# A change to a kernel

A Trainium2 kernel in raw Bass. Each change is traced through the code before it is run; then its result is given, and at the end why.

## The inputs

From the reference program:

~~~python
kernel_name = 'mk_xattn_ffn_d2_seqx_r4_1a9d7b'
~~~

The reference program's inputs, by name, type and shape:

~~~text
x: float32 [4, 512, 512]
ctx_1024: float32 [4, 512, 256]
L0_xattn_in_proj_w: float32 [512, 256]
L0_xattn_conv_w: float32 [512, 4]
L0_xattn_conv_b: float32 [512]
L0_xattn_x_proj_w: float32 [48, 512]
L0_xattn_dt_proj_w: float32 [512, 16]
L0_xattn_dt_proj_b: float32 [512]
L0_xattn_A_log: float32 [512, 16]
L0_xattn_D: float32 [512]
L0_ffn_gate_weight: float32 [64, 512]
L0_ffn_gate_up_proj: float32 [64, 384, 512]
L0_ffn_down_proj: float32 [64, 512, 192]
L0_ffn_similarity: float32 [64, 64]
L1_xattn_Wq: float32 [512, 2048]
L1_xattn_Wk: float32 [256, 2048]
L1_xattn_Wv: float32 [256, 2048]
L1_xattn_Wo: float32 [2048, 512]
L1_xattn_gq: float32 [128]
L1_xattn_gk: float32 [128]
L1_ffn_w1: float32 [2048, 512]
L1_ffn_w2: float32 [512, 2048]
~~~

## The kernel

This version passes the check below. Parts that the changes do not touch are left out, as marked.

~~~python
import concourse.bass as bass
from concourse import mybir
from contextlib import ExitStack
FP32 = mybir.dt.float32
F32R = mybir.dt.float32r
BF16 = mybir.dt.bfloat16
I32 = mybir.dt.int32
U32 = mybir.dt.uint32
ALU = mybir.AluOpType
ACT = mybir.ActivationFunctionType
AX = mybir.AxisListType
P = 128
BATCH, SEQ, DM = 4, 512, 512
ST = SEQ // P
NT = BATCH * ST
EPS = 1e-5
CD = 256
KC = CD // P
DI = 512
EC = DI // P
DS = 16
DR = 16
TAPS = 4
G = 2
NG = DS // G
NE, TOPK, SELK, THRESH = 64, 8, 4, 0.5
FI = 192
KD = DM // P
WS = 4
MAXT = BATCH * SEQ * TOPK // P + NE
MINT = BATCH * SEQ * TOPK // P
FILLS, FILL, FILL_Y = BATCH * NG // 2 - 1, 14, 5
# ... lines 33 to 39 stand in the diff
FN = DM * DF // P
MAGIC = 1.5 * 2.0 ** 23
QMAX = 127.0
def ds1(i):
    return bass.ds(i, 1)
def pool_waits(pool, c, sem, value):
    pool.wait_ge(sem, value).then_inc(c.pool_passed, 1)
def wait(eng, sem, value):
    if not isinstance(value, int) or value > 0:
        eng.wait_ge(sem, value)
def words(x):
    return x.bitcast(FP32)
def kv_step(s):
    return s // (ST * ST), s // ST % ST, s % ST
def kv_product(pe, out, m, s):
    b, t, hg = kv_step(s)
    n = 0
    for k in range(KC):
        for x, w in ((0, 0), (0, 1), (1, 0)):
            mm = pe.matmul(out, m.ctx_t[:, b, x, k, t * P:(t + 1) * P], m.w_kv[w][:, k, hg * DM:(hg + 1) * DM],
                           start=n == 0, stop=n == 3 * KC - 1)
            n += 1
# ... lines 62 to 67 stand in the diff
    def __init__(self, nc, ctx):
        self.nc, self.ctx = nc, ctx
    def sb(self, name, shape, dt=FP32):
        return self.ctx.enter_context(self.nc.sbuf_tensor(name, shape, dt))
    def ps(self, name, shape, dt=FP32):
        return self.ctx.enter_context(self.nc.psum_tensor(name, shape, dt))
    def sem(self, name):
        return self.nc.alloc_semaphore(name)
def make_constants(nc, c):
    const_made = c.const_made
    with nc.Block() as block:
        @block.gpsimd
        def _(pool):
            pool.memset(c.ident[:, :], 0.0).then_inc(const_made, 1)
            pool.memset(c.power[:, :], -0.5)
            pool.wait_ge(const_made, 1)
            pool.affine_select(out=c.ident[:, :], in_=c.ident[:, :], compare_op=ALU.not_equal, fill=1.0,
                               base=0, pattern=[[-1, P]], channel_multiplier=1).then_inc(const_made, 1)
def norm_statistics(nc, c, tag, loads=(), first=0):
    with ExitStack() as ctx:
        p = Pipe(nc, ctx)
        block = ctx.enter_context(nc.Block())
        bn6, bn2 = p.sb(f"{tag}_bn6", [P, NT, 6]), p.sb(f"{tag}_bn2", [P, NT, 2])
        vare = p.sb(f"{tag}_vare", [P, NT])
        stats_made, aggregated = p.sem(f"{tag}_stats_made"), p.sem(f"{tag}_aggregated")
        eps_added, rooted = p.sem(f"{tag}_eps_added"), p.sem(f"{tag}_rooted")
        @block.sync
        def _(sp):
            for out, in_, sem in loads:
                sp.dma_start(out, in_).then_inc(sem, 16)
        @block.vector
        def _(dve):
            with dve.Fori(first, NT) as t:
                dve.bn_stats(bn6[:, ds1(t), :].rearrange("p a b -> p (a b)"),
                             c.X[:, ds1(t), :].rearrange("p a b -> p (a b)")).then_inc(stats_made, 1)
            dve.wait_ge(stats_made, NT - first)
            for t in range(first, NT):
                aggr = dve.bn_aggr(bn2[:, t, :], bn6[:, t, :])
            aggr.then_inc(aggregated, 1)
            dve.wait_ge(aggregated, 1)
            dve.tensor_scalar(out=vare[:, first:NT], in0=bn2[:, first:NT, 1], scalar1=EPS, scalar2=None,
                              op0=ALU.add).then_inc(eps_added, 1)
            dve.wait_ge(rooted, 1)
            dve.scalar_tensor_tensor(out=c.nbias[:, first:NT], in0=bn2[:, first:NT, 0], scalar=-1.0, in1=c.rstd[:, first:NT],
                                     op0=ALU.mult, op1=ALU.mult)
        @block.gpsimd
        def _(pool):
            pool.wait_ge(eps_added, 1)
            pool.tensor_tensor(out=c.rstd[:, first:NT], in0=vare[:, first:NT], in1=c.power[:, first:NT],
                               op=ALU.pow).then_inc(rooted, 1)
def state_space(nc, c, m, d):
    with ExitStack() as ctx:
        p = Pipe(nc, ctx)
        block = ctx.enter_context(nc.Block())
        STEPS = EC * NG
        PAIR = 2 * NG
        GROUPS = BATCH * STEPS // 2
        BR = 3
        w_in = p.sb("w_in", [P, KC, DI])
        w_x = p.sb("w_x", [P, EC, DR + 2 * DS])
        w_dt = p.sb("w_dt", [DR, DI])
        conv_w = p.sb("conv_w", [P, EC, TAPS])
        conv_b, dt_b, d_skip = p.sb("conv_b", [P, EC]), p.sb("dt_b", [P, EC]), p.sb("d_skip", [P, EC])
        a_log, a_neg = p.sb("a_log", [P, EC * DS]), p.sb("a_neg", [P, EC * DS])
        d_diag, minus = p.sb("d_diag", [P, EC, P]), p.sb("minus", [P, P])
        zero2, zeros = p.sb("zero2", [P, 2]), p.sb("zeros", [P, DM])
        conv_diag = p.sb("conv_diag", [P, EC * TAPS, P])
        ctx_t = p.sb("ctx_t", [P, 2, KC, SEQ])
        x_pad = p.sb("x_pad", [P, EC, SEQ + TAPS - 1])
        dbc = p.sb("dbc", [DR + 2 * DS, SEQ])
        pos, mag, den = p.sb("pos", [P, EC, SEQ]), p.sb("mag", [P, EC, SEQ]), p.sb("den", [P, EC, SEQ])
        u, delta, du = p.sb("u", [P, 2, EC, SEQ]), p.sb("delta", [P, 2, EC, SEQ]), p.sb("du", [P, 2, EC, SEQ])
        bn6, bn2, vare = p.sb("n0_bn6", [P, NT, 6]), p.sb("n0_bn2", [P, NT, 2]), p.sb("n0_vare", [P, NT])
        bc = p.sb("bc", [P, BR, 2, G, SEQ])
        b_u = p.sb("b_u", [P, 2, G, SEQ])
        state, c_state = p.sb("state", [P, 2, G * SEQ]), p.sb("c_state", [P, 2, G, SEQ])
        gate, gated = p.sb("gate", [P, EC, SEQ]), p.sb("gated", [P, 2, SEQ])
        decay = [p.ps(f"ps_decay{i}", [P, G * SEQ]) for i in range(2)]
        ps_y = [p.ps(f"ps_y{i}", [P, SEQ]) for i in range(2)]
        bank = [p.ps(f"ps_a{i}", [P, SEQ]) for i in range(2)]
# ... lines 148 to 230 left out
        def _(pe):
            def project(b, ec, out):
                pe.wait_ge(ctx_loaded[b % 2], b // 2 * 16 + 16)
                for k in range(KC):
                    mm = pe.matmul(out[:, :], w_in[:, k, ec * P:(ec + 1) * P], ctx_t[:, b % 2, k, :],
                                   start=k == 0, stop=k == KC - 1)
# ... lines 237 to 678 left out
def router_logits(nc, c, m, d):
    with ExitStack() as ctx:
# ... lines 681 to 692 left out
        pieces = [(m.raw_wv[:, k, :], [m.w_kv[h][:, k, :] for h in range(2)], m.wv_here) for k in range(KC)]
# ... lines 694 to 738 left out
                if t >= LAG:
                    act.wait_ge(logits_made, t - LAG + 1)
                    act.activation(m.logits[:, t - LAG, :], ps_l[(t - LAG) % 2][:, :], ACT.Copy)\
                        .then_inc(logits_kept, 1)
                if t >= 2 and t % 2 == 0 and t // 2 - 1 < len(pieces):
                    high(*pieces[t // 2 - 1])
def route(nc, c, m, d):
    with ExitStack() as ctx:
        p = Pipe(nc, ctx)
        block = ctx.enter_context(nc.Block())
        iota_e = p.sb("iota_e", [P, NT, NE])
        tile_no = p.sb("tile_no", [P, 2])
        expert_no = p.sb("expert_no", [NE, 1])
        ones = p.sb("ones", [P, P], BF16)
        before = p.sb("before", [P, P], BF16)
        line1 = p.sb("line1", [P, NE])
        most, total = p.sb("most", [P, NT]), p.sb("total", [P, NT])
        top = p.sb("top", [P, NT, TOPK])
        idx = p.sb("idx", [P, NT, TOPK], U32)
        idx_f = p.sb("idx_f", [P, NT, TOPK])
        chosen = p.sb("chosen", [P, TOPK, NT, NE], BF16)
        tmp = p.sb("tmp", [P, NT, NE])
        first = p.sb("first", [P, NT, NE], BF16)
        primary, second = p.sb("primary", [P, NT, NE], BF16), p.sb("second", [P, NT, NE], BF16)
        ahead = p.sb("ahead", [P, NT + 1, NE], BF16)
        mask, cand = p.sb("mask", [NE, NE]), p.sb("cand", [NE, NE])
        best8, best_i = p.sb("best8", [NE, 8]), p.sb("best_i", [NE, 8], U32)
        r1, r2 = p.sb("r1", [NE, 1]), p.sb("r2", [NE, 1])
        map_col, map_b = p.sb("map_col", [NE, 1]), p.sb("map_b", [NE, P])
        map_row = p.sb("map_row", [P, NE])
        cnt_i, tiles = p.sb("cnt_i", [P, NE], I32), p.sb("tiles", [P, NE])
        end, base = p.sb("end", [P, NE]), p.sb("base", [P, NE])
        row_of = p.sb("row_of", [P, NT, NE])
        pos_f = p.sb("pos_f", [P, TOPK, NT])
        lt = p.sb("lt", [P, 2, NE])
        te = p.sb("te", [P, 2])
        te_row, packed = p.sb("te_row", [1, 2 * P]), p.sb("packed", [1, P])
        ps_count, ps_fcount, ps_scount = (p.ps(x, [P, DM]) for x in ("ps_count", "ps_fcount", "ps_scount"))
        ps_first, ps_map = ps_count[:, 0:NE], ps_count[:, NE:2 * NE]
        ps_fc, ps_cnt = ps_fcount[0:NE, 0:1], ps_fcount[:, NE:2 * NE]
        ps_sc, ps_te = ps_scount[0:NE, 0:1], ps_scount[0:1, 2 * P:4 * P]
        ps_row = [p.ps(f"ps_row{i}", [P, NT * NE // 2]) for i in range(2)]
        consts, dve_step, exp_done = p.sem("consts"), p.sem("dve_step"), p.sem("exp_done")
        shifted, chosen_made, counted = p.sem("shifted"), p.sem("chosen_made"), p.sem("counted")
        mapped, map_spread, all_made = p.sem("mapped"), p.sem("map_spread"), p.sem("all_made")
        rows_made, te_made, te_turned = p.sem("rows_made"), p.sem("te_made"), p.sem("te_turned")
        diag_set, pos_made = p.sem("diag_set"), p.sem("row_pos_made")
        H = NT // 2
        VB = 3
        v_out = [p.sb(f"kv_v{i}", [P, DM]) for i in range(VB)]
        ps_v = [p.ps(f"ps_kv{i}", [P, DM]) for i in range(VB)]
        v_made, v_kept = p.sem("kv_v_made"), p.sem("kv_v_kept")
        v_stored = [p.sem(f"kv_v_stored{i}") for i in range(VB)]
        @block.sync
        def _(sp):
            sp.dma_start(m.raw_wk[:, :, :], d["w_k"].rearrange("(k p) n -> p k n", p=P)).then_inc(m.wk_here, 16)
            for s in range(KVS):
                b, t, hg = kv_step(s)
                sp.wait_ge(v_kept, s + 1)
                sp.dma_start(m.v_dram[b, t, hg, :, :], v_out[s % VB][:, :]).then_inc(v_stored[s % VB], 16)
            for i in range(VB):
                sp.wait_ge(v_stored[i], 16 * len(range(i, KVS, VB)))
        @block.gpsimd
        def _(pool):
            pool.memset(before[:, :], 1.0).then_inc(diag_set, 1)
            pool.iota(iota_e[:, :, :], pattern=[[0, NT], [1, NE]], base=0, channel_multiplier=0,
                      allow_small_or_imprecise_dtypes=True)
            pool.iota(tile_no[:, :], pattern=[[P, 2]], base=0, channel_multiplier=1,
                      allow_small_or_imprecise_dtypes=True)
            pool.iota(expert_no[:, :], pattern=[[0, 1]], base=0, channel_multiplier=1,
                      allow_small_or_imprecise_dtypes=True)
            pool.memset(ones[:, :], 1.0)
            pool.memset(line1[:, :], 1.0)
            pool.memset(ahead[:, 0, :], 0.0)
            pool.wait_ge(diag_set, 1)
            pool.affine_select(out=before[:, :], in_=before[:, :], compare_op=ALU.is_gt, fill=0.0,
                               base=0, pattern=[[1, P]], channel_multiplier=-1)
            pool.wait_ge(m.sim_loaded, 16)
            pool.affine_select(out=m.sim[:, :], in_=m.sim[:, :], compare_op=ALU.not_equal, fill=1.0,
                               base=0, pattern=[[-1, NE]], channel_multiplier=1).then_inc(consts, 1)
            for n in range(EARLY):
                if n % NT == 0:
                    pool_waits(pool, c, pos_made, n // NT + 1)
                send(pool, m, n).then_inc(m.sent, 16)
        @block.scalar
        def _(act):
            act.wait_ge(shifted, 1)
            act.activation(m.logits[:, :, :], m.logits[:, :, :], ACT.Exp).then_inc(exp_done, 1)
            for s in range(KVS):
                act.wait_ge(v_made, s + 1)
                if s >= VB:
                    act.wait_ge(v_stored[s % VB], 16 * (s // VB))
                act.activation(v_out[s % VB][:, :], ps_v[s % VB][:, :], ACT.Copy).then_inc(v_kept, 1)
        @block.vector
        def _(dve):
            n = [0]
            def link(ins):
                n[0] += 1
                ins.then_inc(dve_step, 1)
                dve.wait_ge(dve_step, n[0])
            def spread(x, last=NE):
                return x.rearrange("p (a b) -> p a b", b=1).broadcast_to([x.shape[0], x.shape[1], last])
            link(dve.tensor_reduce(most[:, :], m.logits[:, :, :], AX.X, ALU.max))
            dve.tensor_tensor(out=m.logits[:, :, :], in0=m.logits[:, :, :], in1=spread(most[:, :]),
                              op=ALU.subtract).then_inc(shifted, 1)
            dve.wait_ge(exp_done, 1)
            link(dve.tensor_reduce(total[:, :], m.logits[:, :, :], AX.X, ALU.add))
            link(dve.reciprocal(total[:, :], total[:, :]))
            link(dve.tensor_tensor(out=m.logits[:, :, :], in0=m.logits[:, :, :], in1=spread(total[:, :]),
                                   op=ALU.mult))
            for t in range(NT):
                mx = dve.max(top[:, t, :], m.logits[:, t, :])
            link(mx)
            for t in range(NT):
                mi = dve.max_index(idx[:, t, :], top[:, t, :], m.logits[:, t, :])
            link(mi)
            link(dve.tensor_reduce(total[:, :], top[:, :, :], AX.X, ALU.add))
            link(dve.tensor_scalar(out=total[:, :], in0=total[:, :], scalar1=1e-12, scalar2=None, op0=ALU.max))
            link(dve.reciprocal(total[:, :], total[:, :]))
            link(dve.tensor_tensor(out=m.weight[:, :, :], in0=top[:, :, :], in1=spread(total[:, :], TOPK),
                                   op=ALU.mult))
            link(dve.tensor_copy(idx_f[:, :, :], idx[:, :, :]))
            dve.wait_ge(consts, 1)
            def one_hot(k):
                return dve.tensor_tensor(out=chosen[:, k, :, :], in0=spread(idx_f[:, :, k]),
                                         in1=iota_e[:, :, :], op=ALU.is_equal)
            for k in range(TOPK):
                oh = one_hot(k)
            link(oh)
            def add(out, a, b):
                return dve.tensor_tensor(out=out, in0=a, in1=b, op=ALU.add)
            for out, k0 in ((primary, 0), (second, SELK)):
                link(add(out[:, :, :], chosen[:, k0, :, :], chosen[:, k0 + 1, :, :]))
                link(add(out[:, :, :], out[:, :, :], chosen[:, k0 + 2, :, :]))
                link(add(out[:, :, :], out[:, :, :], chosen[:, k0 + 3, :, :]))
            dve.sem_inc(chosen_made, 1)
            dve.wait_ge(counted, 1)
            link(dve.tensor_scalar(out=mask[:, :], in0=ps_first[0:NE, :], scalar1=1.0, scalar2=None,
                                   op0=ALU.min))
            link(dve.tensor_tensor(out=cand[:, :], in0=m.sim[:, :], in1=mask[:, :], op=ALU.mult))
            link(dve.tensor_scalar(out=mask[:, :], in0=mask[:, :], scalar1=-1.0, scalar2=1e30,
                                   op0=ALU.add, op1=ALU.mult))
            link(add(cand[:, :], cand[:, :], mask[:, :]))
            link(dve.max(best8[:, :], cand[:, :]))
            link(dve.max_index(best_i[:, :], best8[:, :], cand[:, :]))
            link(dve.tensor_copy(map_col[:, :], best_i[:, 0:1]))
            link(dve.tensor_scalar(out=r1[:, :], in0=ps_fc[:, :], scalar1=0.0, scalar2=None, op0=ALU.is_equal))
            link(dve.tensor_scalar(out=r2[:, :], in0=ps_sc[:, :], scalar1=0.0, scalar2=None, op0=ALU.is_gt))
            link(dve.tensor_tensor(out=r1[:, :], in0=r1[:, :], in1=r2[:, :], op=ALU.mult))
            link(dve.tensor_scalar(out=r2[:, :], in0=best8[:, 0:1], scalar1=THRESH, scalar2=None, op0=ALU.is_ge))
            link(dve.tensor_tensor(out=r1[:, :], in0=r1[:, :], in1=r2[:, :], op=ALU.mult))
            link(dve.tensor_tensor(out=map_col[:, :], in0=map_col[:, :], in1=expert_no[:, :], op=ALU.subtract))
            link(dve.tensor_tensor(out=map_col[:, :], in0=map_col[:, :], in1=r1[:, :], op=ALU.mult))
            link(add(map_col[:, :], map_col[:, :], expert_no[:, :]))
            dve.tensor_copy(map_b[:, :], map_col[:, :].broadcast_to([NE, P])).then_inc(mapped, 1)
            dve.wait_ge(map_spread, 1)
            link(dve.tensor_copy(map_row[:, :], ps_map[:, :]))
            map_all = map_row[:, :].rearrange("p (a e) -> p a e", a=1).broadcast_to([P, NT, NE])
            for k in range(SELK, TOPK):
                link(dve.tensor_tensor(out=tmp[:, :, :], in0=chosen[:, k, :, :], in1=map_all, op=ALU.mult))
                link(dve.tensor_reduce(idx_f[:, :, k], tmp[:, :, :], AX.X, ALU.add))
                link(one_hot(k))
            link(add(first[:, :, :], primary[:, :, :], chosen[:, SELK, :, :]))
            for k in range(SELK + 1, TOPK):
                link(add(first[:, :, :], first[:, :, :], chosen[:, k, :, :]))
            for t in range(NT):
                link(add(ahead[:, t + 1, :], ahead[:, t, :], first[:, t, :]))
# ... lines 906 to 925 left out
            for k in range(TOPK):
# ... lines 927 to 932 left out
                elif SELK <= k < TOPK - 1:
# ... lines 934 to 947 left out
                              scalar2=None, op0=ALU.logical_shift_right)
        @block.tensor
        def _(pe):
            def values(s0, s1):
                for s in range(s0, s1):
                    wait(pe, v_kept, s - VB + 1)
                    kv_product(pe, ps_v[s % VB][:, :], m, s).then_inc(v_made, 1)
            values(0, 16)
            pe.wait_ge(consts, 1)
            pe.wait_ge(chosen_made, 1)
            for t in range(NT):
                st = dict(start=t == 0, stop=t == NT - 1)
                pe.matmul(ps_first[:, :], ones[:, :], primary[:, t, :], **st)
                pe.matmul(ps_fc[:, :], primary[:, t, :], ones[:, 0:1], **st)
                mm = pe.matmul(ps_sc[:, :], second[:, t, :], ones[:, 0:1], **st)
            mm.then_inc(counted, 1)
            values(16, 18)
            pe.wait_ge(mapped, 1)
            pe.matmul(ps_map[:, :], map_b[:, :], c.ident[0:NE, 0:NE], start=True, stop=True).then_inc(map_spread, 1)
            values(18, 33)
            pe.wait_ge(all_made, 1)
            for h in range(2):
                pe.matmul(ps_row[h][:, :], before[:, :],
                          first[:, h * H:(h + 1) * H, :].rearrange("p t e -> p (t e)"), start=True, stop=False)
                pe.matmul(ps_row[h][:, :], ones[:, :],
                          ahead[:, h * H:(h + 1) * H, :].rearrange("p t e -> p (t e)"), start=False, stop=True)
            pe.matmul(ps_cnt[:, :], ones[:, :], ahead[:, NT, :], start=True, stop=True).then_inc(rows_made, 1)
            values(33, 37)
            pe.wait_ge(te_made, 1)
            for h in range(2):
                mm = pe.matmul(ps_te[:, h * P:(h + 1) * P], te[:, h:h + 1], c.ident[:, :], start=True, stop=True)
            mm.then_inc(te_turned, 1)
            values(37, KVS)
def dispatch(nc, c, m, d):
    with ExitStack() as ctx:
        p = Pipe(nc, ctx)
        block = ctx.enter_context(nc.Block())
        KB = 8
        G4, NG4 = ST, BATCH
        raw = m.raw_wk
        g_q, g_k, gain = p.sb("g_q", [P, 1]), p.sb("g_k", [P, 1]), p.sb("gain", [P, 1])
        sq = p.sb("kv_sq", [P, G4, DM])
        ssum, rs = p.sb("kv_ssum", [P, 2, NH]), p.sb("kv_rs", [P, 2, NH])
        half, slope = p.sb("kv_half", [P, NH], I32), p.sb("kv_slope", [P, NH])
        k_n = p.sb("kv_kn", [P, G4, DM])
        k_out = p.sb("kv_k", [P, G4, DM])
        ps_k = [p.ps(f"ps_kk{i}", [P, DM]) for i in range(KB)]
        gains, gain_made = p.sem("gains"), p.sem("gain_made")
        raw_high, raw_low = p.sem("kv_raw_high"), p.sem("kv_raw_low")
        k_made, k_squared, summed = p.sem("kv_k_made"), p.sem("kv_squared"), p.sem("kv_summed")
        k_summed = p.sem("kv_k_summed")
        rooted, k_normed = p.sem("kv_rooted"), p.sem("kv_k_normed")
        k_turned, k_kept = p.sem("kv_k_turned"), p.sem("kv_k_kept")
        k_stored = [p.sem(f"kv_k_stored{i}") for i in range(G4)]
        ROOT_STEPS = 12
        def steps(hg, g):
            return [(hg * NT + g * G4 + t, g * G4 + t) for t in range(G4)]
        def rolled(eng, first, second):
            with eng.Fori(0, ST) as hg:
                for g in range(NG4 + 1):
                    if g < NG4:
                        for s, n in steps(hg, g):
                            first(hg, s, n)
                    if g >= 1:
                        for s, n in steps(hg, g - 1):
                            second(hg, s, n)
        @block.sync
        def _(sp):
            with nc.allow_non_contiguous_dma(reason="one value a partition"):
                sp.dma_start(g_q[:, :], d["g_q"].rearrange("(p a) -> p a", a=1)).then_inc(gains, 16)
                sp.dma_start(g_k[:, :], d["g_k"].rearrange("(p a) -> p a", a=1)).then_inc(gains, 16)
            for i in range(G4):
                sp.sem_inc(k_stored[i], 16)
            with sp.Fori(0, ST) as hg:
                for n in range(NT):
                    sp.wait_ge(k_kept, hg * NT + n + 1 + KB)
                    sp.dma_start(m.k_dram[n // ST, n % ST, ds1(hg), :, :].rearrange("a p l -> (a p) l"),
                                 k_out[:, n % G4, :]).then_inc(k_stored[n % G4], 16)
            for i in range(G4):
                sp.wait_ge(k_stored[i], 16 * KVS // G4 + 16)
        @block.gpsimd
        def _(pool):
            for n in range(EARLY, NT * TOPK):
                send(pool, m, n).then_inc(m.sent, 16)
            pool.wait_ge(m.sent, 16 * NT * TOPK)
        @block.tensor
        def _(pe):
            pe.sem_inc(k_turned, G4)
            def product(hg, s, n):
                pe.wait_ge(k_kept, s + 1)
                pe.wait_ge(raw_low, hg + 1)
                b, t, i = n // ST, n % ST, 0
                for k in range(KC):
                    for x, w in ((0, 0), (0, 1), (1, 0)):
                        mm = pe.matmul(ps_k[n % KB][:, :], m.ctx_t[:, b, x, k, t * P:(t + 1) * P],
                                       m.w_kv[w][:, k, bass.ds(hg * DM, DM)], start=i == 0, stop=i == 3 * KC - 1)
                        i += 1
                mm.then_inc(k_made, 1)
            def turn(hg, s, n):
                pe.wait_ge(k_normed, s + 1)
                for h in range(ST):
                    tr = pe.transpose(ps_k[n % KB][:, h * P:(h + 1) * P], k_n[:, n % G4, h * P:(h + 1) * P],
                                      c.ident[:, :])
                tr.then_inc(k_turned, 1)
            rolled(pe, product, turn)
        @block.scalar
        def _(act):
            act.sem_inc(k_kept, KB)
            act.sem_inc(k_summed, G4 // 2)
            def square(hg, s, n):
                act.wait_ge(k_made, s + 1)
                if n % 2 == 0:
                    act.wait_ge(summed, hg * (NT // 2) + n // 2 + 1)
                    act.activation(sq[:, n % G4, :], ps_k[n % KB][:, :], ACT.Square).then_inc(k_squared, 1)
                    return
                act.wait_ge(k_summed, hg * (NT // 2) + n // 2 + 1)
                for h in range(ST):
                    i = n % G4 * ST + h
                    a = act.activation(sq[:, n % G4, h * HD:(h + 1) * HD], ps_k[n % KB][:, h * HD:(h + 1) * HD],
                                       ACT.Square, accum_out=ssum[:, n // G4 % 2, i:i + 1])
                a.then_inc(k_summed, 1)
            def keep(hg, s, n):
                act.wait_ge(k_turned, s + 1 + G4)
                act.wait_ge(k_stored[n % G4], (hg * NG4 + n // G4) * 16 + 16)
                act.activation(k_out[:, n % G4, :], ps_k[n % KB][:, :], ACT.Copy, scale=gain[:, 0:1]).then_inc(k_kept, 1)
            act.wait_ge(m.wk_here, 16)
            for hg in range(ST):
                of = slice(hg * DM, (hg + 1) * DM)
                act.activation(m.w_kv[0][:, :, of], raw[:, :, of], ACT.Copy).then_inc(raw_high, 1)
            act.wait_ge(gain_made, 1)
            rolled(act, square, keep)
        @block.vector
        def _(dve):
            dve.sem_inc(summed, G4 // 2)
            def by_head(x):
                return x.rearrange("p (h n) -> p h n", h=ST)
            def root(hg, g):
                x, y = ssum[:, g % 2, :], rs[:, g % 2, :]
                done = [0]
                def link(ins):
                    done[0] += 1
                    ins.then_inc(rooted, 1)
                    dve.wait_ge(rooted, (hg * NG4 + g) * ROOT_STEPS + done[0])
                link(dve.tensor_scalar(out=x, in0=x, scalar1=HD * EPS, scalar2=None, op0=ALU.add))
                link(dve.tensor_scalar(out=half[:, :], in0=x.bitcast(I32), scalar1=1, scalar2=None,
                                       op0=ALU.logical_shift_right))
                link(dve.tensor_scalar(out=y.bitcast(I32), in0=half[:, :], scalar1=-1.0, scalar2=float(0x5f3759df),
                                       op0=ALU.mult, op1=ALU.add))
                for _ in range(3):
                    link(dve.scalar_tensor_tensor(out=slope[:, :], in0=y, scalar=-0.5, in1=y, op0=ALU.mult,
                                                  op1=ALU.mult))
                    link(dve.tensor_tensor(out=slope[:, :], in0=slope[:, :], in1=x, op=ALU.mult))
                    link(dve.scalar_tensor_tensor(out=y, in0=slope[:, :], scalar=1.5, in1=y, op0=ALU.add,
                                                  op1=ALU.mult))
                assert done[0] == ROOT_STEPS
            for hg in range(ST):
                of = slice(hg * DM, (hg + 1) * DM)
                dve.wait_ge(raw_high, hg + 1)
                dve.tensor_tensor(out=m.w_kv[1][:, :, of], in0=raw[:, :, of], in1=m.w_kv[0][:, :, of],
                                  op=ALU.subtract).then_inc(raw_low, 1)
            dve.wait_ge(gains, 32)
            dve.scalar_tensor_tensor(out=gain[:, :], in0=g_q[:, :], scalar=HD ** 0.5, in1=g_k[:, :],
                                     op0=ALU.mult, op1=ALU.mult).then_inc(gain_made, 1)
            with dve.Fori(0, ST) as hg:
                for g in range(NG4):
                    for n in range(g * G4, (g + 1) * G4, 2):
                        dve.wait_ge(k_squared, hg * (NT // 2) + n // 2 + 1)
                        dve.tensor_reduce(ssum[:, g % 2, n % G4 * ST:(n % G4 + 1) * ST], by_head(sq[:, n % G4, :]),
# ... lines 1116 to 1119 left out
                    for s, n in steps(hg, g):
                        dve.wait_ge(k_turned, s + 1)
                        dve.tensor_tensor(out=by_head(k_n[:, n % G4, :]), in0=by_head(ps_k[n % KB][:, :]),
                                          in1=rs[:, g % 2, n % G4 * ST:(n % G4 + 1) * ST]
                                          .rearrange("p (h n) -> p h n", n=1).broadcast_to([P, ST, HD]),
                                          op=ALU.mult).then_inc(k_normed, 1)
def experts(nc, c, m, d):
    with ExitStack() as ctx:
# ... lines 1128 to 1182 left out
        def _(pool):
# ... lines 1184 to 1206 left out
            def load_heads(kind, j):
# ... lines 1208 to 1212 left out
                else:
                    for h in range(2):
                        pool.dma_start(raw_w[:, h, :], d["w_o"][bass.ds((j * 2 + h) * HD, HD), :]).then_inc(aw_loaded, 16)
# ... lines 1216 to 1478 left out
def attention(nc, c, m, d):
    with ExitStack() as ctx:
# ... lines 1481 to 1484 left out
        NPP = BATCH * NH // U
        NU = BATCH * NH
        w_q = p.sb("w_q", [P, 2, 2, KD, HD], F32R)
# ... lines 1488 to 1499 left out
        RING, PER = 4, TOPK * ST
# ... lines 1501 to 1508 left out
        f_arrived = [p.sem(f"f_arrived{i}") for i in range(2 * TOPK)]
# ... lines 1510 to 1535 left out
        def arriving(u, i):
            b, n = u // NH, u % NH * 3 + i
            if b + 1 >= BATCH or not 0 <= n < PER:
                return None
            return b * PER + n, (b + 1) * ST + n // TOPK, n % TOPK
        def token_tile(u, lag):
            b, k = u // NH, u % NH - lag
# ... lines 1543 to 1554 left out
        def _(sp):
            def load_q(u):
                wait(sp, q_made, u - 1)
                sp.dma_start(words(w_q[:, u % 2, :, :, :].rearrange("p a k l -> p (a k l)")),
                             m.wq_dram[u % NH, :, :, :, :].rearrange("p a k l -> p (a k l)"))\
                    .then_inc(wq_loaded[u % 2], 16)
            def load_kv(u):
                b, h = u // NH, u % NH
                wait(sp, k_low, u - 1)
                hg, n = h // ST, h % ST * HD
                sp.dma_start(raw_k[:, u % 2, :].rearrange("p (t l) -> p t l", t=ST),
                             m.k_dram[b, :, hg, :, n:n + HD].rearrange("t p l -> p t l")).then_inc(kv_loaded[u % 2], 16)
                wait(sp, v_low, u - 1)
                sp.dma_start(raw_v[:, u % 2, :].rearrange("p (t l) -> p t l", t=ST),
                             m.v_dram[b, :, hg, :, n:n + HD].rearrange("t p l -> p t l")).then_inc(kv_loaded[u % 2], 16)
# ... lines 1570 to 1700 left out
        def _(act):
# ... lines 1702 to 1747 left out
            def token_part(pp, k):
                tok = token_tile(pp * U + k, 2)
                if tok:
                    act.wait_ge(t_turned, tok[0] + 1)
                    b = tok[1] // ST
                    wait(act, q_made, NH * (b - 1))
# ... lines 1754 to 1782 left out
        def _(pool):
# ... lines 1784 to 1819 left out
            def ended_root(pp, k):
                b, k = (pp * U + k) // NH - 1, (pp * U + k) % NH - HG
# ... lines 1822 to 1825 left out
            def prologue(pool):
# ... lines 1827 to 1830 left out
                for t in range(ST):
                    for k in range(TOPK):
                        if t >= 2:
                            pool.wait_ge(f_added, (t - 2) * TOPK + k + 1)
                        pool.indirect_dma_start(first_slot(t, k), None, m.y_dram,
                                                bass.IndirectOffsetOnAxis(ap=m.pos[:, k, t:t + 1], axis=0))\
                            .then_inc(f_arrived[t % 2 * TOPK + k], 16)
# ... lines 1838 to 1863 left out
        def _(dve):
# ... lines 1865 to 1867 left out
            def q_mean_part(pp, k):
# ... lines 1869 to 1871 left out
                dve.tensor_scalar(out=q_ms[:, :], in0=ps_b[:, 0:ST], scalar1=HD * EPS, scalar2=None, op0=ALU.add)\
# ... lines 1873 to 1918 left out
            def token_stats(pp, k):
                tok = token_tile(pp * U + k, 0)
                if tok:
                    n, t = tok
                    dve.wait_ge(added, (n + 1) * TOPK)
# ... lines 1924 to 1930 left out
            def ended_stats(pp, k):
                b, k = (pp * U + k) // NH - 1, (pp * U + k) % NH - HG
# ... lines 1933 to 1961 left out
            def prologue(dve):
                def combine(t):
                    for k in range(TOPK):
                        n = t * TOPK + k
                        dve.wait_ge(f_arrived[t % 2 * TOPK + k], 16 * (t // 2 + 1))
# ... lines 1967 to 1970 left out
                    dve.wait_ge(f_added, (t + 1) * TOPK)
# ... lines 1972 to 2158 left out
                dve.tensor_scalar(out=xq[par][:, :], in0=x, scalar1=-MAGIC, scalar2=None, op0=ALU.add)\
                    .then_inc(xq_made, 1)
            def hidden_scales(t, par):
                dve.wait_ge(gelu_made, t * 4 + 4)
                wait(dve, y_added, t - 3)
                scales(t, base_hidden(t), hf[par][:, :], stat[:, t % 4, 3:6], c.w_step[:, 1:2])
                dve.sem_inc(h_scaled, 1)
            def clip(t, par):
                dve.wait_ge(h_shifted, t + 1)
                for i in range(2):
                    x = hf[par][:, i * DF // 2:(i + 1) * DF // 2]
                    dve.tensor_scalar(out=x, in0=x, scalar1=MAGIC - QMAX - 1.0, scalar2=MAGIC + QMAX,
                                      op0=ALU.max, op1=ALU.min).then_inc((h_clipped, h_half_clipped)[i], 1)
            def add(t, par):
                dve.wait_ge(y_made, t + 1)
                x = c.X[:, ds1(t), :].rearrange("p a l -> p (a l)")
                dve.scalar_tensor_tensor(out=x, in0=ps_y[:, :], scalar=stat[:, t % 4, 5:6], in1=x,
                                         op0=ALU.mult, op1=ALU.add).then_inc(y_added, 1)
            def base_ahead(t):
                return t * 7 + max(t - 1, 0) * 4
            def base_hidden(t):
                return min(t + 2, NT) * 7 + t * 4
            dve.tensor_copy(ident[:, :], c.ident[:, :]).then_inc(ident_made, 1)
            schedule(dve, (1, hidden_scales), (3, add), (-1, ahead), (1, clip))
class Holder:
    pass
STAGES = 4
def program(nc, d, out, stages=STAGES):
    with ExitStack() as ctx:
        p = Pipe(nc, ctx)
        c = Holder()
        c.X = p.sb("X", [P, NT, DM])
        c.ident = p.sb("ident", [P, P])
        c.power = p.sb("power", [P, P])
        c.rstd = p.sb("rstd", [P, NT])
        c.nbias = p.sb("nbias", [P, NT])
        c.w_step = p.sb("w_step", [P, 2])
        c.ternary_dram = [nc.dram_tensor(f"ternary{i}_dram", [P, FN], BF16, kind="Internal").ap() for i in range(2)]
        c.pool_passed = nc.alloc_semaphore("pool_passed")
        c.const_made = nc.alloc_semaphore("const_made")
        make_constants(nc, c)
        with nc.cleanup_on_exit():
            m = Holder()
            m.rows_dram = nc.dram_tensor("rows_dram", [FILLS * FILL * P, DM], FP32, kind="Internal").ap()
            m.y_dram = nc.dram_tensor("y_dram", [(MINT + FILLS * FILL_Y) * P, DM], FP32, kind="Internal").ap()
            assert min(m.rows_dram.shape[0], m.y_dram.shape[0]) >= (MAXT + 2) * P
            m.bc_dram = nc.dram_tensor("bc_dram", [BATCH, 2 * DS, SEQ], FP32, kind="Internal").ap()
            state_space(nc, c, m, d)
        if stages >= 2:
            scratch = lambda name, shape, dt=FP32: nc.dram_tensor(name, shape, dt, kind="Internal").ap()
            m.sums_dram = scratch("sums_dram", [1, 2 * P])
            m.k_dram = scratch("k_dram", [BATCH, ST, ST, P, DM])
            m.v_dram = scratch("v_dram", [BATCH, ST, ST, P, DM])
            m.wq_dram = scratch("wq_dram", [NH, P, 2, KD, HD])
            m.wo_dram = scratch("wo_dram", [NH, P, 2, DM])
            moe = ctx.enter_context(ExitStack())
            q = Pipe(nc, moe)
            m.pos = q.sb("pos_row", [P, TOPK, NT], U32)
            m.weight = q.sb("weight", [P, NT, TOPK])
            m.table = q.sb("table", [1, T_PAIRS + 1], I32)
            with nc.cleanup_on_exit():
                with ExitStack() as first:
                    q = Pipe(nc, first)
                    m.xn = q.sb("xn", [P, NT, DM])
                    m.logits = q.sb("logits", [P, NT, NE])
                    m.sim = q.sb("sim", [NE, NE])
                    m.sim_loaded = q.sem("sim_loaded")
                    m.ctx_t = q.sb("kv_ctx", [P, BATCH, 2, KC, SEQ], F32R)
                    m.w_kv = [q.sb(f"kv_w{i}", [P, KC, NH * HD], F32R) for i in range(2)]
                    with ExitStack() as raws:
                        q = Pipe(nc, raws)
                        m.raw_wv = q.sb("raw_wv", [P, KC, NH * HD])
                        m.raw_ctx = q.sb("raw_ctx", [P, BATCH, KC * SEQ])
                        m.wv_here, m.ctx_here = q.sem("wv_here"), q.sem("ctx_here")
                        m.w_gate, m.gate_loaded = q.sb("w_gate", [P, KD, NE]), q.sem("gate_loaded")
                        norm_statistics(nc, c, "n1", [
                            (m.w_gate[:, :, :], d["gate_w"].rearrange("(k p) e -> p k e", p=P), m.gate_loaded),
                            (m.sim[:, :], d["similarity"], m.sim_loaded),
                            (m.raw_wv[:, :, :], d["w_v"].rearrange("(k p) n -> p k n", p=P), m.wv_here),
                            (m.raw_ctx[:, :, :].rearrange("p b (k l) -> p (b k) l", k=KC),
                             d["ctx_t"].rearrange("(b k p) l -> p (b k) l", p=P, k=KC), m.ctx_here)])
                        router_logits(nc, c, m, d)
                    q = Pipe(nc, first)
                    m.raw_wk, m.wk_here, m.sent = q.sb("raw_wk", [P, KC, NH * HD]), q.sem("wk_here"), q.sem("sent")
                    route(nc, c, m, d)
                    dispatch(nc, c, m, d)
                experts(nc, c, m, d)
        if stages >= 3:
            with nc.cleanup_on_exit():
                attention(nc, c, m, d)
            moe.close()
        if stages >= 4:
            m.w1q = p.sb("w1q", [P, KD, DF], BF16)
            m.w2q = p.sb("w2q", [P, KF, DM], BF16)
            m.w_here = [nc.alloc_semaphore("w1_here"), nc.alloc_semaphore("w2_here")]
            loads = [(w[:, :, :].rearrange("p k n -> p (k n)"), c.ternary_dram[i], m.w_here[i])
                     for i, w in enumerate((m.w1q, m.w2q))]
            norm_statistics(nc, c, "n3", loads, first=(BATCH - 1) * ST)
            feed_forward(nc, c, m)
        store_output(nc, c, out)
def store_output(nc, c, out):
    stored = nc.alloc_semaphore("stored")
    with nc.Block() as block:
        @block.sync
        def _(sp):
            sp.dma_start(out.rearrange("(t p) n -> p t n", p=P), c.X[:, :, :]).then_inc(stored, 16)
            sp.wait_ge(stored, 16)
def kernel(x, ctx_1024, L0_xattn_in_proj_w, L0_xattn_conv_w, L0_xattn_conv_b, L0_xattn_x_proj_w,
           L0_xattn_dt_proj_w, L0_xattn_dt_proj_b, L0_xattn_A_log, L0_xattn_D, L0_ffn_gate_weight,
           L0_ffn_gate_up_proj, L0_ffn_down_proj, L0_ffn_similarity, L1_xattn_Wq, L1_xattn_Wk,
           L1_xattn_Wv, L1_xattn_Wo, L1_xattn_gq, L1_xattn_gk, L1_ffn_w1, L1_ffn_w2):
    import numpy as np
    import concourse.bacc as bacc
    from concourse.bass_utils import run_bass_kernel_spmd as run
    A = np.asarray
    arrays = {
        "x": A(x).reshape(BATCH * SEQ, DM),
        "ctx_t": A(ctx_1024).transpose(0, 2, 1).reshape(BATCH * CD, SEQ),
        "in_proj": A(L0_xattn_in_proj_w).T,
        "conv_w": A(L0_xattn_conv_w),
        "conv_b": A(L0_xattn_conv_b),
        "x_proj": A(L0_xattn_x_proj_w).T,
        "dt_proj": A(L0_xattn_dt_proj_w).T,
        "dt_b": A(L0_xattn_dt_proj_b),
        "a_log": A(L0_xattn_A_log),
        "d_skip": A(L0_xattn_D),
        "gate_w": A(L0_ffn_gate_weight).T,
        "similarity": A(L0_ffn_similarity),
        "w_q": A(L1_xattn_Wq).reshape(KD, P, NH, HD).transpose(2, 1, 0, 3).reshape(NH, P, KD * HD),
        "w_k": A(L1_xattn_Wk), "w_v": A(L1_xattn_Wv), "w_o": A(L1_xattn_Wo),
        "g_q": A(L1_xattn_gq), "g_k": A(L1_xattn_gk),
        "w1": A(L1_ffn_w1).T, "w2": A(L1_ffn_w2).T,
        "gate_up": A(L0_ffn_gate_up_proj).reshape(NE, 2 * FI, KD, P).transpose(0, 3, 2, 1).reshape(NE, P, KD * 2 * FI),
        "down": A(L0_ffn_down_proj).reshape(NE, DM, 2, FI // 2).transpose(0, 3, 2, 1).reshape(NE, FI // 2, 2 * DM),
    }
    arrays = {k: np.ascontiguousarray(v) for k, v in arrays.items()}
    nc = bacc.Bacc("TRN2", target_bir_lowering=False, num_devices=1)
    d = {k: nc.dram_tensor("in_" + k, v.shape, mybir.dt.from_np(v.dtype), kind="ExternalInput").ap()
         for k, v in arrays.items()}
    out = nc.dram_tensor("out", (BATCH * SEQ, DM), FP32, kind="ExternalOutput").ap()
    program(nc, d, out)
    r = run(nc, [{"in_" + k: v for k, v in arrays.items()}], core_ids=[0])
    return r.results[0]["out"].reshape(BATCH, SEQ, DM)
~~~

## The check

Each version is built for the chip and then run in the instruction-level simulator with its race detector on. The run must end, and the outputs must be finite and agree with the reference within bounds. A version can fail by a data race, a semaphore race, a deadlock, NaN or inf, wrong values, a read of memory that it has not written, or a refusal by the build. The simulator fills memory that was never written with NaN and refuses most reads of bytes that still belong to an earlier tile. The race detector takes semaphore waits and drains, with what follows from them, as order. Queue order serves between TensorE's matmuls and transposes, except in the row-tile case below; on another engine it does not order a compute instruction's write after an earlier compute instruction's read, whatever the distance. It also counts as data races, when nothing orders them, two engines on one PSUM bank and 32-partition quadrant, reads included; two matmuls from different row tiles of one tiling mode into one bank and quadrant; and two Pool instructions in which different Q7 cores both read or both write the same 16 partitions, the cores being counted from each operand's start partition. A wait on an engine's compute instruction covers its earlier compute instructions. Most reads of SBUF or PSUM bytes last written under another tensor's name are refused, padding included.

## Change 1, to the kernel above

~~~diff
--- before.py
+++ after.py
@@ -33,7 +33,7 @@
 T_END, T_PAIRS = P, P + NE
 EB = (NE - 1).bit_length()
 NH, HD = 16, 128
-EARLY = 26
+EARLY, FLYING = 26, 2
 KVS = BATCH * (SEQ // P) * (NH * HD // DM)
 DF = 2048
 KF = DF // P
@@ -62,6 +62,7 @@
     return mm
 def send(pool, m, n):
     k, t = n // NT, n % NT
+    wait(pool, m.sent, 16 * (n - FLYING + 1))
     return pool.indirect_dma_start(m.rows_dram, bass.IndirectOffsetOnAxis(ap=m.pos[:, k, t:t + 1], axis=0),
                                    m.xn[:, t, :], None)
 class Pipe:
~~~

### Trace

1. Hunk 1 adds the constant `FLYING = 2` beside `EARLY = 26`. Hunk 2 adds `wait(pool, m.sent, 16 * (n - FLYING + 1))` to `send`, on the Pool queue, before each indirect scatter. It touches the semaphore `m.sent` only; no buffer, bank, shape or access pattern changes. `send` is called in `route` for n = 0..25 and in `dispatch` for n = 26..127.

2. Names and operands. `send` is a module function and `FLYING` a module constant, defined before any call. `wait` skips integer values not above 0. `m.sent` is created with `m.raw_wk, m.wk_here, m.sent = ...` before `route(nc, c, m, d)`. Pool already waits on `m.sent` at the end of `dispatch`, so the form of the instruction is not new.

3. First trips. n = 0: value 16 * (-1) = -16, skipped. n = 1: value 0, skipped. Two scatters are then issued, each with `.then_inc(m.sent, 16)`. n = 2: value 16, with 32 increments possible from scatters 0 and 1. n = 3: value 32, with 48 possible from scatters 0, 1 and 2.

4. Can the wait block for ever? At n the Pool queue has issued n scatters, giving 16n increments, and the wait needs 16(n - 1). For n = 127 that is 2016 of 2032. The needed increments come from transfers already issued, and DMA engines do not wait on semaphores themselves. No cycle arises among these lines.

5. Interplay with the neighbouring waits. At n = 0 and n = 16, `pool_waits(pool, c, pos_made, n // NT + 1)` comes before `send`. At n = 16 the new wait asks for 240 with 256 possible. `pos_made` is produced by the vector engine in lines left out; the printed lines show no vector, scalar or tensor wait on `m.sent`, so delaying Pool here stalls no producer that Pool needs. That closes deadlock as far as the print goes.

6. Block boundary. `dispatch` starts at n = 26 with value 16 * 25 = 400 and 416 possible. `m.sent` is not cleared between the two calls in `program`; both sit in one `cleanup_on_exit`. The count continues, and the last wait, `pool.wait_ge(m.sent, 16 * NT * TOPK)`, is 2048 for 128 scatters, the full total.

7. Does value 16 at n = 2 name one set of increments? Scatters 0 and 1 are both outstanding, and both raise `m.sent`. The Trainium skill's DMA page states that the engines finish independently, that a SWDGE transfer gets one +1 from each of 16 engines, and that with two DMAs in flight on one semaphore a wait for the earlier count can be filled by the later one's early increments. So 16 may be scatter 0 whole, scatter 1 whole, or a mixture such as 10 + 6.

8. Could something order scatter 1's increments after scatter 0's? Between the issues stands only the skipped wait of n = 1. Both leave the same Pool queue, but the DMA page says that two DMAs through one engine are not ordered in completion, and nothing orders transfers across the 16 engines. The semaphore write is strongly ordered within one SDMA engine only. The ambiguity stays open.

9. A middle trip, n = 10: value 144, scatters 0..9 issued, 160 possible. Scatters 8 and 9 can be in flight together, and either can supply the last 16. At n = 127 it is 2016 against 2032. The same ambiguity recurs at later trips.

10. Contrast with the old code: its only printed wait on `m.sent` was 2048, which needs all increments, so only one set could meet it. Other overlapping streams use one semaphore per slot, such as `v_stored[s % VB]` and `f_arrived[...]`, with waits on full counts.

11. Data consequences. The new wait releases no buffer: `m.xn` tiles and `m.pos` are only read by the scatters, destination rows go by position, and the final 2048 still covers everything. Values would therefore come out right; the fault lies in the semaphore alone.

12. Ranking: no data race, space change or hang is found. The wait at n = 2 is met by either of two unordered increments on every schedule, which is a wait that different increments can meet. The forecast is that the race detector reports a semaphore race on `m.sent`, first in `route`.

Verdict before the run: it fails with a semaphore race (chance of passing: 8 in 100).

### Result

The version failed with a semaphore race.

~~~text
SemaphoreRace: Pool (I-4711) waits for semaphore $117 sent >= 16, which can be met by Pool (I-4705) (incremented it to 16) and also by Pool (I-4708) (incremented it to 32): on hardware the wait may pass after either.
~~~

## Trying a fix

Step 7 found this: `sent >= 16` is the wait at n = 2. I-4705, which brings the count to 16, is scatter 0, and I-4708, bringing 32, is scatter 1. Each flying slot needs its own semaphore, so both issuing loops and the closing wait change too.

~~~diff
--- before.py
+++ after.py
@@ -63,5 +63,5 @@
 def send(pool, m, n):
     k, t = n // NT, n % NT
-    wait(pool, m.sent, 16 * (n - FLYING + 1))
+    wait(pool, m.sent[n % FLYING], 16 * (n // FLYING))
     return pool.indirect_dma_start(m.rows_dram, bass.IndirectOffsetOnAxis(ap=m.pos[:, k, t:t + 1], axis=0),
                                    m.xn[:, t, :], None)
@@ -821,5 +821,5 @@
                 if n % NT == 0:
                     pool_waits(pool, c, pos_made, n // NT + 1)
-                send(pool, m, n).then_inc(m.sent, 16)
+                send(pool, m, n).then_inc(m.sent[n % FLYING], 16)
         @block.scalar
         def _(act):
@@ -1030,6 +1030,7 @@
         def _(pool):
             for n in range(EARLY, NT * TOPK):
-                send(pool, m, n).then_inc(m.sent, 16)
-            pool.wait_ge(m.sent, 16 * NT * TOPK)
+                send(pool, m, n).then_inc(m.sent[n % FLYING], 16)
+            for i in range(FLYING):
+                pool.wait_ge(m.sent[i], 16 * len(range(i, NT * TOPK, FLYING)))
         @block.tensor
         def _(pe):
@@ -2241,5 +2242,6 @@
                         router_logits(nc, c, m, d)
                     q = Pipe(nc, first)
-                    m.raw_wk, m.wk_here, m.sent = q.sb("raw_wk", [P, KC, NH * HD]), q.sem("wk_here"), q.sem("sent")
+                    m.raw_wk, m.wk_here = q.sb("raw_wk", [P, KC, NH * HD]), q.sem("wk_here")
+                    m.sent = [q.sem(f"sent{i}") for i in range(FLYING)]
                     route(nc, c, m, d)
                     dispatch(nc, c, m, d)
~~~

Scatter n waits for n - 2, the last earlier user of its slot, so only one set of increments meets each wait and at most two scatters fly. At n = 26 slot 0 needs 208 from 13 scatters; both final counts are 1024. The patch adds one semaphore, and a left-out use of `m.sent` as a single semaphore would break. Both risks look small. Chance of passing: 92 in 100.

The patched version passed the check.

The run confirms that the build and the detector accept two semaphores, and that no left-out line needs `m.sent` as a single one; the patched version was not run on a chip. The patch cures the fault and holds the limit of two scatters in flight that the change aimed at. The shared count did not hold it: a mixture such as 10 + 6 could let scatter 2 be issued while scatters 0 and 1 were both unfinished. The patch costs one more semaphore. The hunks were tested together, so none is proven alone.

## Why change 1 failed

The deciding rule is in the message and in the Trainium skill's DMA page: transfers finish independently, and a later one's increments can fill an earlier one's count. Before the change, the only printed wait on `m.sent` asked for all 2048 increments, which only one set can supply.

On a chip the wait could pass early (not run), but no printed line relies on it to protect data: it only limits scatters in flight.

The trace in hindsight. The forecast before the run of change 1 was right, and by the real cause. Steps 7 and 8 decided it, and they hold. The totals in the message are those that the trace counted.

The recounts hold: 240 of 256 at n = 16, 400 of 416 at n = 26, 144 of 160 at n = 10, 2016 of 2032 at n = 127.

Step 5 rested partly on left-out vector lines behind `pos_made`, and step 11 on where `m.pos` is written, also left out. The patched version keeps the same gating by `pos_made` and ends, which settles the deadlock doubt for two-deep throttling in the simulator.

To carry over. When a wait for fewer than all issued increments is added on a semaphore shared by several DMAs in flight, count what can have arrived at that wait. If more increments are possible than it asks for, look at each increment that the wait does not count. It is safe when it is ordered after the wait or after the increments that the wait counts. If it is ordered after neither, different transfers can meet the wait, and a semaphore for each in-flight slot, waited on for that slot's full count, is a cure.
